# A change to a kernel

A Trainium2 kernel in raw Bass. Each change is traced through the code before it is run; then its result is given, and at the end why.

## The inputs

From the reference program:

~~~python
kernel_name = 'mk_prb_d1_jaxref_r8_18a394'
~~~

The reference program's inputs, by name, type and shape:

~~~text
L0_attn_x: float32 [8, 512, 128]
L0_attn_c_attn_w: float32 [384, 128]
L0_attn_c_attn_b: float32 [384]
L0_attn_q2l_w: float32 [32, 8]
L0_attn_q2l_b: float32 [32]
L0_attn_kv2l_w: float32 [32, 8]
L0_attn_kv2l_b: float32 [32]
L0_attn_l2o_w: float32 [8, 32]
L0_attn_l2o_b: float32 [8]
L0_attn_wqk_w: float32 [32, 32]
L0_attn_wqk_b: float32 [32]
L0_attn_cproj_w: float32 [128, 128]
L0_attn_cproj_b: float32 [128]
L0_ffn_router_w: float32 [7, 128]
L0_ffn_routing_bias: float32 [7]
L0_ffn_sw1: float32 [352, 128]
L0_ffn_sw2: float32 [128, 352]
L0_ffn_sw3: float32 [352, 128]
L0_ffn_ew1: float32 [7, 352, 128]
L0_ffn_ew2: float32 [7, 128, 352]
L0_ffn_ew3: float32 [7, 352, 128]
~~~

## The kernel

This version passes the check below. Parts that the changes do not touch are left out, as marked.

~~~python
import numpy as np
import concourse.bass as bass
from concourse import mybir
from contextlib import ExitStack
F32 = mybir.dt.float32
F32R = mybir.dt.float32r
BF16 = mybir.dt.bfloat16
I32 = mybir.dt.int32
U32 = mybir.dt.uint32
ALU = mybir.AluOpType
ACT = mybir.ActivationFunctionType
AX = mybir.AxisListType
B, T, C = 8, 512, 128
H = 16
HD = C // H
L = 32
I = 352
E = 7
P = 128
N = B * T
NT = N // P
HG = P // L
G_PER_PAIR = H // HG
PAIRS = B // 2
PT = 2 * T
QT = T // P
STEPS = PAIRS * H
GROUPS = STEPS // HG
SLOTS = 6
KROWS = 3 * L
# ... lines 31 to 39 stand in the diff
TT = TC // P
CHUNKS = N // TC
CW = C + 4
YRING = 4
ETILES = NT + E - 1
# ... lines 45 to 50 stand in the diff
    cos = np.repeat(np.cos(ang), 2, axis=1).T
    sin = np.repeat(np.sin(ang), 2, axis=1).T
    sign = np.where(np.arange(L) % 2 == 0, -1.0, 1.0)[:, None]
    mask = np.zeros((P, T), np.float32)
    mask[:, T - P:] = np.where(np.arange(P)[None, :] <= np.arange(P)[:, None], 0.0, MASKED)
    sumsel = np.zeros((P, 2 * YW), np.float32)
    for q in range(4):
        for d in range(YW):
            sumsel[L * q + d, (q // 2) * YW + d] = 1.0
# ... lines 60 to 64 left out
    return {
        "pad": pad,
        "meta": meta,
        "ident": np.eye(P, dtype=np.float32),
# ... lines 69 to 71 left out
        "sumsel": sumsel,
# ... lines 73 to 78 left out
def build(nc, d, out):
    ctx = ExitStack()
    with ctx:
        def keep(name, shape, dt):
            return ctx.enter_context(nc.sbuf_tensor(name, shape, dt))
        def sem(name):
            return ctx.enter_context(nc.semaphore(name))
        bank = [ctx.enter_context(nc.psum_tensor(f"bank{i}", [P, 512], F32)) for i in range(8)]
        xn_rows = nc.dram_tensor("xn_rows", [N, C], F32, kind="Internal").ap()
        sorted_x = nc.dram_tensor("sorted_x", [ETABLE * P, CW], F32, kind="Internal").ap()
        ident = keep("ident_sb", [P, P], F32)
# ... lines 90 to 99 left out
        with attn_stack:
            def sb(name, shape, dt):
                return attn_stack.enter_context(nc.sbuf_tensor(name, shape, dt))
# ... lines 103 to 114 left out
            sumsel = sb("sumsel_sb", [P, 2 * YW], F32)
# ... lines 116 to 124 left out
            prologue(nc, d, bank, sem, ident, xnT, wf, biases, wqk, wqk_b, wvT, wout, const_row, cosr, sinr, mask,
                     sumsel, consts, meta, xn_rows, sorted_x)
            attention(nc, d, bank, sem, sb, shared_in, w13s, w2s, xres, mixed_out, consts, ident, xnT, pos, w_shared,
                      meta, tile_expert, xH, xL, wf, biases, wqk, wqk_b, wvT, wout, const_row, cosr, sinr, mask,
                      sumsel, xn_rows, sorted_x, out)
        experts(nc, d, bank, sem, shared_in, w13s, w2s, mixed_out, ident, xnT, w_shared, tile_expert, sorted_x,
                out)
def prologue(nc, d, bank, sem, ident, xnT, wf, biases, wqk, wqk_b, wvT, wout, const_row, cosr, sinr, mask, sumsel,
# ... lines 133 to 135 left out
    with tmp:
        def sb(name, shape, dt):
            return tmp.enter_context(nc.sbuf_tensor(name, shape, dt))
# ... lines 139 to 175 left out
        with nc.Block() as block:
# ... lines 177 to 228 left out
            def _(pe):
                def transposes(i):
                    for t in range(XB * i, XB * (i + 1)):
# ... lines 232 to 234 left out
                        nc.tensor.transpose(bank[t // 4 % 2][:, P * (t % 4):P * (t % 4 + 1)], x[:, t, :],
                                            ident[:]).then_inc(xt_ready, 1)
                def logits(i):
                    for t in range(XB * i, XB * (i + 1)):
                        if t % 4 == 0:
                            pe.wait_ge(xt_copied, t // 4 + 1)
                        last = nc.tensor.matmul(LG[:, E * t:E * (t + 1)], xnT[:, P * t:P * (t + 1)], routerT[:],
                                                start=True, stop=True, skip_group_check=True)
                    last.then_inc(logits_ready, 1)
# ... lines 244 to 248 left out
                for k in range(4):
                    for g in range(G_PER_PAIR):
                        first, n = k // 2, 2 if k == 2 else 1
                        at = k * G_PER_PAIR + g
                        step = 2 * G_PER_PAIR
                        dst = bank[2][:, at:at + 1] if n == 1 else bank[2][:, at:at + step + 1:step]
                        last = nc.tensor.matmul(dst, spread[:, k, P * g:P * (g + 1)], bqkv[:, first:first + n],
                                                start=True, stop=True, skip_group_check=True)
                last.then_inc(bias_ready, 1)
# ... lines 258 to 266 left out
            def _(dve):
                def norm_stats(i):
                    dve.wait_ge(x_in[i], 16)
                    for t in range(XB * i, XB * (i + 1)):
                        last = nc.vector.bn_stats(stats[:, t, :], x[:, t, :])
                    last.then_inc(stats_ready, 1)
                    dve.wait_ge(stats_ready, i + 1)
                    for t in range(XB * i, XB * (i + 1)):
                        last = nc.vector.bn_aggr(mv[:, t, :], stats[:, t, :])
                    last.then_inc(mean_ready, 1)
# ... lines 277 to 279 left out
                def normalise(i):
                    dve.wait_ge(sd_ready, i + 1)
                    nc.vector.reciprocal(rstd[:, XB * i:XB * (i + 1)], sd[:, XB * i:XB * (i + 1)]
                                         ).then_inc(rstd_ready, 1)
                    dve.wait_ge(rstd_ready, i + 1)
                    for t in range(XB * i, XB * (i + 1)):
                        nc.vector.tensor_scalar(x[:, t, :], x[:, t, :], mv[:, t, 0:1], rstd[:, t:t + 1],
                                                ALU.subtract, ALU.mult).then_inc(xn_ready, 1)
                def fold_rest(k):
                    dve.wait_ge(fold_high, k + 1)
                    nc.vector.tensor_tensor(wf[:, k, 1, :], bank[4 + k][:], wf[:, k, 0, :].bitcast(F32),
                                            ALU.subtract).then_inc(fold_low, 1)
# ... lines 292 to 305 left out
def attention(nc, d, bank, sem, sb, shared_in, w13s, w2s, xres, mixed_out, consts, ident, xnT, pos, w_shared,
              meta, tile_expert, xH, xL, wf, biases, wqk, wqk_b, wvT, wout, const_row, cosr, sinr, mask, sumsel,
              xn_rows, sorted_x, out):
    Kst = sb("Kst", [P, SLOTS, PT], F32R)
    Qst = sb("Qst", [P, SLOTS, PT], F32R)
# ... lines 311 to 313 left out
    dQL = sb("dQL", [P, 2, PT], F32R)
    tk1 = sb("tk1", [P, PT], F32)
# ... lines 316 to 330 stand in the diff
    GC = G_PER_PAIR * C
    kvT = yn_flat[:, 0:GC].rearrange("p (g c) -> p g c", c=C)
# ... lines 333 to 343 left out
    before = sb("before", [P, E], F32)
# ... lines 345 to 350 left out
    posf = sb("posf", [P, NT], F32)
    small = sb("small", [P, NT], F32)
# ... lines 353 to 358 stand in the diff
    prefix_ready, routed, pos_ready = sem("prefix_ready"), sem("routed"), sem("pos_ready")
    meta_set = sem("meta_set")
    set_up = sem("set_up")
    y_clear = sem("y_clear")
    xh_ready, xl_ready = sem("xh_ready"), sem("xl_ready")
    pa_ready, pb_ready, pa_used, pb_used = sem("pa_ready"), sem("pb_ready"), sem("pa_used"), sem("pb_used")
    k_roped, q_roped, kh_ready, kl_ready, qh_ready = (sem("k_roped"), sem("q_roped"), sem("kh_ready"),
# ... lines 366 to 375 stand in the diff
    xres_in, xres_const = sem("xres_in"), sem("xres_const")
    row_in = [sem(f"row_in{i}") for i in range(4)]
    row_sorted = [sem(f"row_sorted{i}") for i in range(4)]
    FIRST, LAST = -2 * HG - 1, STEPS + 1
# ... lines 380 to 387 left out
    def split_pair(n):
        return (n + 9) // H if (n + 9) % H == 0 and (n + 9) // H < PAIRS else None
    def out_part(n):
        pair, part = n // H - 1, n % H - 1
        return (pair, part) if 0 <= pair < PAIRS - 1 and 0 <= part < 4 else (None, None)
# ... lines 393 to 396 left out
    with nc.Block() as block:
        @block.sync
        def _(sp):
# ... lines 400 to 404 left out
            for n in range(FIRST, LAST):
                r = n + 2
                if 0 <= r < NT:
                    if r >= 4:
                        sp.wait_ge(row_sorted[r % 4], 16 * (r // 4))
# ... lines 410 to 422 stand in the diff
                    if h == 0:
                        sp.wait_ge(kh_ready, 2 * G + 2)
                        sp.wait_ge(kl_ready, 2 * G + 2)
# ... lines 426 to 432 stand in the diff
                    for r, (kd, qd) in enumerate(((dKH, dQH), (dKL, dQH), (dKH, dQL))):
                        sp.dma_start(Kst[L * r:L * r + L, slot, :].bitcast(F32),
                                     kd[rows, G % 2, :].bitcast(F32)).then_inc(filled[slot], 16)
                        sp.dma_start(Qst[L * r:L * r + L, slot, :].bitcast(F32),
                                     qd[rows, G % 2, :].bitcast(F32)).then_inc(filled[slot], 16)
                if n % H == 7 and 0 <= n < STEPS:
                    pair = n // H
                    if pair:
                        sp.wait_ge(mixed_out, 16 * pair)
                    sp.dma_start(xres[:], d["x"][PT * pair:PT * (pair + 1), :].rearrange("(t p) c -> p t c", p=P)
                                 ).then_inc(xres_in, 16)
                pair, part = out_part(n)
                if part == 3:
                    sp.wait_ge(o_added, 2 * pair + 2)
                    sp.dma_start(out[PT * pair:PT * (pair + 1), :].rearrange("(t p) c -> p t c", p=P),
                                 xres[:]).then_inc(mixed_out, 16)
            for half in range(2):
                sp.wait_ge(o_added, 2 * (PAIRS - 1) + half + 1)
                rows = slice(PT * (PAIRS - 1) + T * half, PT * (PAIRS - 1) + T * (half + 1))
                sp.dma_start(out[rows, :].rearrange("(t p) c -> p t c", p=P),
                             xres[:, QT * half:QT * (half + 1), :]).then_inc(mixed_out, 16)
            for i in range(4):
                sp.wait_ge(row_sorted[i], 16 * (NT // 4))
        @block.gpsimd
        def _(pool):
# ... lines 458 to 470 stand in the diff
                    pool.wait_ge(pb_used, PB_USES * G + 4)
                    nc.gpsimd.tensor_tensor(tq1[:, T:PT], tq1[:, T:PT], tq2[:, T:PT], ALU.add).then_inc(q_roped, 1)
                if n % H == 11 and 0 <= n < STEPS:
                    pair = n // H
                    pool.wait_ge(xres_in, 16 * (pair + 1))
                    pool.wait_ge(wout_copied, 1)
                    nc.gpsimd.tensor_tensor(xres[:], xres[:], const_row[:].unsqueeze(1).to_broadcast([P, 2 * QT, C]),
                                            ALU.add).then_inc(xres_const, 1)
# ... lines 479 to 486 stand in the diff
                    pair = split_pair(n)
                    if pair is not None and j == 1:
                        pool.wait_ge(xh_ready, pair + 1)
                        nc.gpsimd.tensor_tensor(xL[:], xnT[:, PT * pair:PT * (pair + 1)], xH[:].bitcast(F32),
                                                ALU.subtract).then_inc(xl_ready, 1)
# ... lines 492 to 502 left out
                    if part == 3 and j >= 2:
# ... lines 504 to 509 left out
                        nc.gpsimd.tensor_tensor(dQL[:, G % 2, half], tq2[:, half], dQH[:, G % 2, half].bitcast(F32),
                                                ALU.subtract).then_inc(ql_ready, 1)
                    if part == 2 and j >= 2:
                        half = slice(T * (j - 2), T * (j - 1))
                        pool.wait_ge(kh_ready, 2 * G + j - 1)
                        nc.gpsimd.tensor_tensor(dKL[:, G % 2, half], tk1[:, half], dKH[:, G % 2, half].bitcast(F32),
                                                ALU.subtract).then_inc(kl_ready, 1)
                if 0 <= n < NT:
                    if n == 0:
                        pool.wait_ge(pos_ready, 1)
                        pool.wait_ge(set_up, 2)
# ... lines 521 to 528 left out
        def _(act):
            for n in range(FIRST, LAST):
                if n == ROUTE:
                    act.wait_ge(l_clipped, 1)
                    nc.scalar.activation(pr[:], lg[:], ACT.Exp, scale=-1.0).then_inc(neg_exp, 1)
                G, part = chunk(n)
                for i in range(8):
# ... lines 536 to 554 stand in the diff
                        nc.scalar.copy(ysb[:], Y[:]).then_inc(y_copied, 1)
                    pair, opart = out_part(n)
                    if opart in (0, 2) and i == 6:
                        act.wait_ge(ynT_ready, 2 * pair + opart // 2 + 1)
                        if 2 * pair + opart // 2:
                            act.wait_ge(out_ready, 2 * pair + opart // 2)
                        nc.scalar.copy(yT[:], M[:]).then_inc(ynT_copied, 1)
                    pair = split_pair(n)
                    if pair is not None and i == 2:
                        if pair:
                            act.wait_ge(pa_ready, pa_base(G_PER_PAIR * pair - 1) + 4)
                            act.wait_ge(pb_ready, PB_USES * (G_PER_PAIR * pair - 1) + 4)
                            act.wait_ge(xl_ready, pair)
                        nc.scalar.copy(xH[:], xnT[:, PT * pair:PT * (pair + 1)]).then_inc(xh_ready, 1)
                    if i in (1, 3) and part == 2:
                        f = i // 2
                        act.wait_ge(k_roped, 2 * G + f + 1)
                        if G >= 2 and f == 0:
                            for h in range(HG):
                                m = HG * (G - 2) + h
                                act.wait_ge(filled[m % SLOTS], 96 * (m // SLOTS + 1))
                        nc.scalar.copy(dKH[:, G % 2, T * f:T * (f + 1)], tk1[:, T * f:T * (f + 1)]
# ... lines 577 to 589 left out
                    if part == 3 and i == 7 and G % 2 == 0:
# ... lines 591 to 593 left out
                        nc.scalar.copy(v[:, G // 2 % 2, :, :, 0:HD].rearrange("p t h d -> p (t h) d"),
                                       PA[:].rearrange("p (t d) -> p t d", d=HD)).then_inc(pa_used, 1)
            for half in range(2):
                act.wait_ge(ynT_ready, 2 * (PAIRS - 1) + half + 1)
                if half == 0:
                    act.wait_ge(out_ready, 2 * (PAIRS - 1))
# ... lines 600 to 609 stand in the diff
            def pv(m, js):
                head = m % (2 * HG)
                vs = v[:, m // (2 * HG) % 2].rearrange("p t h c -> p t (h c)")
                at = YW * head - (VW if m % 2 else 0)
                if js[0] == 0:
                    pe.wait_ge(pa_used, v_use(m // HG))
                    if m % 2 == 0:
                        if m:
                            pe.wait_ge(y_copied, m // 2)
                        else:
                            pe.wait_ge(y_clear, 1)
                            pe.wait_ge(set_up, 3)
# ... lines 622 to 631 stand in the diff
                    last.then_inc(pv_done, 1)
            def project(G, part, piece):
                g = G % G_PER_PAIR
# ... lines 635 to 648 left out
            for t in range(NT // 2, NT):
                last = nc.tensor.matmul(LG[:, E * t:E * (t + 1)], xnT[:, P * t:P * (t + 1)], routerT[:],
                                        start=True, stop=True, skip_group_check=True)
            last.then_inc(logits_ready, 1)
            for n in range(FIRST, LAST):
                G, part = chunk(n)
# ... lines 655 to 666 stand in the diff
                                             Kst[0:SROWS, n % SLOTS, T * b + P * j:T * b + P * (j + 1)],
# ... lines 668 to 676 stand in the diff
                            if k >= 2:
                                pe.wait_ge(s_max, k - 1)
                            nc.tensor.matmul(S[b][:, 0:w],
# ... lines 680 to 703 stand in the diff
                        last.then_inc(out_ready, 1)
                        issued["o"] += 1
                    if (part, slot) in PIECES:
                        project(G, *PIECES[part, slot])
                    if part == 3 and slot in (0, 1):
                        f = slot
                        pe.wait_ge(q_roped, 2 * G + f + 1)
                        if f == 0:
                            pe.wait_ge(pa_used, pa_base(G) + 4)
                        else:
# ... lines 714 to 716 left out
                    if part == 3 and slot >= 2 and G % 2 == 0:
                        pe.wait_ge(pa_used, pa_base(G) + 5)
                        for t in range(QT * (slot - 2), QT * (slot - 1)):
                            tok = PT * (G // G_PER_PAIR) + P * t
                            g = G % G_PER_PAIR
                            last = nc.tensor.matmul(PA[:, 2 * HG * HD * t:2 * HG * HD * (t + 1)],
                                                    xnT[:, tok:tok + P],
                                                    wvT[:, HG * HD * g:HG * HD * (g + 2)], start=True, stop=True,
                                                    skip_group_check=True)
                        if slot == 3:
                            last.then_inc(pa_ready, 1)
                if n == FIRST:
                    pe.wait_ge(out_in, 16 * 5)
                    for g in range(G_PER_PAIR):
                        last = nc.tensor.matmul(M[:, 0:C], oproj[:, g, :], kvT[:, g, :], start=(g == 0),
                                                stop=(g == G_PER_PAIR - 1), skip_group_check=True)
                    last.then_inc(m1_ready, 1)
                if n == FIRST + 1:
                    pe.wait_ge(m1_copied, 1)
                    for g in range(G_PER_PAIR):
                        at = 4 * G_PER_PAIR + g
                        last = nc.tensor.matmul(M[:, C:C + 1], oproj[:, g, :], biases[:, at:at + 1],
                                                start=(g == 0), stop=(g == G_PER_PAIR - 1), skip_group_check=True)
                    last.then_inc(o_ready, 1)
                if n == FIRST + 2:
                    pe.wait_ge(o_spread, 2)
                    nc.tensor.matmul(M[:, 2 * C:3 * C], m1T, cprojT, start=True, stop=True, skip_group_check=True)
                    nc.tensor.matmul(M[:, 3 * C:4 * C], o_rep, cprojT, start=True, stop=True,
                                     skip_group_check=True).then_inc(wout_ready, 1)
                if n == ROUTE + 1:
                    pe.wait_ge(onehot_ready, 1)
                    pe.wait_ge(wout_copied, 1)
                    nc.tensor.matmul(M[:, 0:E * NT], tri[:], oh[:].rearrange("p e t -> p (e t)"),
                                     start=True, stop=True, skip_group_check=True)
                    nc.tensor.matmul(M[:, 2 * P:2 * P + E * NT], ones[:], oh[:].rearrange("p e t -> p (e t)"),
# ... lines 752 to 758 stand in the diff
                                                sumsel[:].rearrange("p (b c) -> p b c", b=2), start=True, stop=True,
                                                skip_group_check=True)
                    last.then_inc(z_ready, 1)
                    issued["z"] += 1
            pe.wait_ge(z_used, STEPS // 2)
            pe.wait_ge(pa_used, pa_base(GROUPS))
            pe.wait_ge(pb_used, PB_USES * GROUPS)
            pe.wait_ge(s_max, 8 * STEPS)
            for half in range(2):
                for t in range(QT):
                    last = nc.tensor.transpose((PA, PB)[half][:, P * t:P * (t + 1)],
                                               yn[:, (PAIRS - 1) % 2, QT * half + t, :], ident[:])
                last.then_inc(ynT_ready, 1)
            for half in range(2):
                pe.wait_ge(ynT_copied, 2 * (PAIRS - 1) + half + 1)
                for t in range(QT):
                    last = nc.tensor.matmul(S[half][:, C * t:C * (t + 1)], (yT, tk1)[half][:, P * t:P * (t + 1)],
                                            wout[:], start=True, stop=True, skip_group_check=True)
                last.then_inc(out_ready, 1)
        @block.vector
        def _(dve):
# ... lines 780 to 785 left out
            def choose_expert():
                dve.wait_ge(logits_ready, 3)
                chain(nc.vector.tensor_tensor(lg[:], LG[:, 0:E * NT].rearrange("p (t e) -> p e t", e=E),
                                              router_b[:].unsqueeze(2).to_broadcast([P, E, NT]), ALU.add))
# ... lines 790 to 792 left out
                chain(nc.vector.reciprocal(pr[:], pr[:]))
                chain(nc.vector.tensor_reduce(pm[:], pr[:].rearrange("p e t -> p t e"), AX.X, ALU.max))
                chain(nc.vector.tensor_tensor(oh[:], pr[:], pm[:].unsqueeze(1).to_broadcast([P, E, NT]),
                                              ALU.is_equal))
                chain(nc.vector.tensor_tensor(oh[:], oh[:], rank[:].unsqueeze(2).to_broadcast([P, E, NT]), ALU.mult))
                chain(nc.vector.tensor_reduce(ms[:], oh[:].rearrange("p e t -> p t e"), AX.X, ALU.max))
                nc.vector.tensor_tensor(oh[:], oh[:], ms[:].unsqueeze(1).to_broadcast([P, E, NT]),
# ... lines 800 to 824 left out
            def token_slots():
# ... lines 826 to 833 left out
                chain(nc.vector.tensor_tensor(cum[:], cum[:], oh[:], ALU.mult))
# ... lines 835 to 837 left out
            def rope(G, part, piece):
# ... lines 839 to 852 left out
                if ab == 0:
                    dve.wait_ge(pa_ready, pa_base(G) + 2 * part + f + 1)
                    nc.vector.scalar_tensor_tensor(t1[:, xs], PA[:], bias, cosr[:], ALU.add, ALU.mult
                                                   ).then_inc(pa_used, 1)
                else:
                    dve.wait_ge(pb_ready, PB_USES * G + 2 * part + f + 1)
                    nc.vector.scalar_tensor_tensor(t2[:, xs], PB[:], bias, sinr[:], ALU.add, ALU.mult
                                                   ).then_inc(pb_used, 1)
            for n in range(FIRST, LAST):
# ... lines 862 to 868 left out
                    token_slots()
                G, part = chunk(n)
# ... lines 871 to 881 stand in the diff
                                                       ).then_inc(s_max, 1)
                    pair, opart = out_part(n)
                    if opart in (1, 3) and i == 5:
                        dve.wait_ge(out_ready, 2 * pair + opart // 2 + 1)
                        dve.wait_ge(xres_const, pair + 1)
                        half = xres[:, 2 * (opart - 1):2 * (opart - 1) + QT, :].rearrange("p t c -> p (t c)")
# ... lines 888 to 904 stand in the diff
                if n == FIRST + 1:
                    dve.wait_ge(o_ready, 1)
                    nc.vector.tensor_tensor(o_col, M[:, C:C + 1], out_b, ALU.add).then_inc(o_spread, 1)
                    dve.wait_ge(o_spread, 1)
                    nc.vector.tensor_scalar(o_rep, ones[:], o_col, None, ALU.mult).then_inc(o_spread, 1)
                if n == FIRST + 2:
                    dve.wait_ge(wout_ready, 1)
                    nc.vector.tensor_copy(wout[:], M[:, 2 * C:3 * C])
                    nc.vector.tensor_tensor(const_row[:], M[:, 3 * C:4 * C], cproj_b, ALU.add).then_inc(wout_copied, 1)
                if 0 <= n - 1 < STEPS and n % 2 == 0:
                    m = n - 2
                    Z = M[:, 0:2 * YW * QT].rearrange("p (t h c) -> p t h c", t=2 * QT, h=2)
                    dve.wait_ge(z_ready, n // 2)
                    nc.vector.reciprocal(rz[:], Z[:, :, :, HD]).then_inc(rz_ready, 1)
                    dve.wait_ge(rz_ready, n // 2)
                    pair, head = m // H, m % H
                    if head == 0 and pair >= 2:
                        dve.wait_ge(ynT_ready, 2 * (pair - 1))
                    o = yn[:, pair % 2, :, HD * head:HD * (head + 2)].rearrange("p t (h d) -> p t h d", h=2)
                    nc.vector.tensor_tensor(o, Z[:, :, :, 0:HD], rz[:].unsqueeze(3).to_broadcast([P, 2 * QT, 2, HD]),
                                            ALU.mult).then_inc(z_used, 1)
            dve.wait_ge(xres_const, PAIRS)
            for half in range(2):
                dve.wait_ge(out_ready, 2 * (PAIRS - 1) + half + 1)
                rows = xres[:, QT * half:QT * (half + 1), :].rearrange("p t c -> p (t c)")
                nc.vector.tensor_tensor(rows, rows, S[half][:], ALU.add).then_inc(o_added, 1)
def experts(nc, d, bank, sem, shared_in, w13s, w2s, mixed_out, ident, xnT, w_shared, tile_expert, sorted_x,
            out):
    tmp = ExitStack()
    with tmp:
        def sb(name, shape, dt):
            return tmp.enter_context(nc.sbuf_tensor(name, shape, dt))
# ... lines 937 to 961 left out
        gT_ready, gT_copied, y_ready, y_copied = (sem("gT_ready"), sem("gT_copied"), sem("ye_ready"),
# ... lines 963 to 968 left out
        XT, Y, GT, SY = bank[4], bank[5], bank[6:8], bank[6:8]
# ... lines 970 to 972 left out
        with nc.Block() as block:
# ... lines 974 to 989 left out
            def _(pool):
# ... lines 991 to 996 left out
                for t in range(ETILES):
                    pool.wait_ge(y_copied, t + 1)
# ... lines 999 to 1056 left out
            def _(pe):
# ... lines 1058 to 1061 left out
                def shared_hidden(c):
                    pe.wait_ge(xc_low, c + 1)
                    for k in range(3):
# ... lines 1065 to 1067 left out
                        for half in range(2):
                            cols = slice(half * I + P * k, half * I + P * k + IC[k])
                            last = split_product(bank[2 * (u % 2) + half][0:IC[k], :], w13sH[:, cols],
                                                 w13sL[:, cols], xcH[:, c % 2, :], xcL[:, c % 2, :])
                        last.then_inc(sh_ready, 1)
                def shared_out(c):
# ... lines 1074 to 1076 left out
                    for t in range(TT):
                        for k in range(3):
                            last = nc.tensor.matmul(SY[c % 2][:, C * t:C * (t + 1)],
                                                    hT[0:IC[k], c % 2, k, P * t:P * (t + 1)],
                                                    w2s[0:IC[k], k, :], start=(k == 0), stop=(k == 2),
                                                    skip_group_check=True)
# ... lines 1083 to 1100 left out
                for t in range(ETILES + 2):
                    if t < ETILES:
# ... lines 1103 to 1109 left out
                        for half in range(2):
                            cols = slice(I * half, I * (half + 1))
                            last = split_product(bank[2 * (t % 2) + half][:, 0:I], xsH[:, t % 2, :], xsL[:, t % 2, :],
# ... lines 1113 to 1116 left out
                    if 1 <= t <= ETILES:
# ... lines 1118 to 1123 left out
                        for k in range(3):
                            last = nc.tensor.transpose(GT[u % 2][0:IC[k], P * k:P * (k + 1)],
                                                       gg[:, u % 2, P * k:P * k + IC[k]], ident[:])
                        last.then_inc(gT_ready, 1)
                    if t >= 2:
# ... lines 1129 to 1132 left out
                        for k in range(3):
                            last = nc.tensor.matmul(Y[:, P * (u % 2):P * (u % 2 + 1)], gT[0:IC[k], u % 2, k, :],
# ... lines 1135 to 1138 left out
            def _(dve):
# ... lines 1140 to 1170 left out
                def shared_add(c):
                    dve.wait_ge(so_ready, c + 1)
                    for t in range(TT * c, TT * (c + 1)):
                        last = nc.vector.scalar_tensor_tensor(
# ... lines 1175 to 1255 left out
~~~

## The check

Each version is built for the chip and then run in the instruction-level simulator with its race detector on. The run must end, and the outputs must be finite and agree with the reference within bounds. A version can fail by a data race, a semaphore race, a deadlock, NaN or inf, wrong values, a read of memory that it has not written, or a refusal by the build. The simulator fills memory that was never written with NaN and refuses most reads of bytes that still belong to an earlier tile.

## Change 1, to the kernel above

~~~diff
--- before.py
+++ after.py
@@ -31,9 +31,8 @@
 SROWS = KROWS + 2
 VW = HD + 1
 YW = 2 * VW
-PW = [T, T, T // 2, P]
-POFF = [0, T, 2 * T, 2 * T + T // 2]
-PCOLS = sum(PW)
+PW = [T - P * j for j in range(QT)]
+PCOLS = T + P
 IC = [P, P, I - 2 * P]
 PB_USES = 5
 TC = 512
@@ -45,6 +44,10 @@
 ETABLE = ETILES + 2
 MASKED = -3.0e38
 SCALE = float(L) ** -0.5
+def key_tile(b, slot):
+    return slot if b == 0 else QT - 1 - slot
+def prob_at(b, j):
+    return (j if b == 0 else QT - 1 - j), (0 if 2 * PW[j] < PCOLS else PCOLS - PW[j])
 def shape_constants():
     inv = (1.0 / np.float32(10000.0) ** (np.arange(0, L, 2, dtype=np.float32) / np.float32(L))).astype(np.float32)
     ang = np.outer(np.arange(T, dtype=np.float32), inv).astype(np.float32)
@@ -316,15 +319,14 @@
     tq1 = sb("tq1", [P, PT], F32)
     tk2 = sb("tk2", [P, PT], F32)
     tq2 = sb("tq2", [P, PT], F32)
-    prob = sb("prob", [P, 2, 2, PCOLS], F32)
+    prob = sb("prob", [P, 2, QT, PCOLS], F32)
     v = sb("v", [P, 2, 2 * QT, 2 * HG, YW], F32)
     ysb = sb("ysb", [P, T], F32)
     yn = sb("yn", [P, 2, 2 * QT, C], F32)
     yT = sb("yT", [C, QT * P], F32)
     scratch = sb("scratch", [P, 2, T], BF16)
     mx = sb("mx", [P, 2, 2 * QT], F32)
-    nm = sb("nm", [P, 2, 4 * QT], F32R)
-    nmT = sb("nmT", [4 * QT, 2, P], F32R)
+    mxT = sb("mxT", [2 * QT, 2, 2, P], F32R)
     rz = sb("rz", [P, 2 * QT, 2], F32)
     xrow = sb("xrow", [P, 4, CW], F32)
     yn_flat = yn[:].rearrange("p a t c -> p (a t c)")
@@ -353,6 +355,7 @@
     S = bank[0:2]
     ST = bank[2:4]
     Y, PA, PB, M = bank[4], bank[5], bank[6], bank[7]
+    MXT = M[0:2 * QT, T - P:T]
     l_clipped, neg_exp, onehot_ready = sem("l_clipped"), sem("neg_exp"), sem("onehot_ready")
     out_in, m1_ready, m1_copied, o_ready = sem("out_in"), sem("m1_ready"), sem("m1_copied"), sem("o_ready")
     o_spread, wout_ready, wout_copied = sem("o_spread"), sem("wout_ready"), sem("wout_copied")
@@ -366,10 +369,9 @@
                                                       sem("kl_ready"), sem("qh_ready"))
     ql_ready = sem("ql_ready")
     filled = [sem(f"filled{i}") for i in range(SLOTS)]
-    neg_in = [sem(f"neg_in{i}") for i in range(2)]
+    mx_in = [sem(f"mx_in{i}") for i in range(2)]
     s_ready, s_max = sem("s_ready"), sem("s_max")
-    neg_high, neg_ready, negT_ready, negT_copied = (sem("neg_high"), sem("neg_ready"), sem("negT_ready"),
-                                                    sem("negT_copied"))
+    mxT_ready, mxT_high, mxT_copied = sem("mxT_ready"), sem("mxT_high"), sem("mxT_copied")
     st_ready, exp_done, cut_done, pv_done = sem("st_ready"), sem("exp_done"), sem("cut_done"), sem("pv_done")
     y_copied, z_ready, rz_ready, z_used = sem("y_copied"), sem("z_ready"), sem("rz_ready"), sem("z_used")
     ynT_ready, ynT_copied, out_ready, o_added = sem("ynT_ready"), sem("ynT_copied"), sem("out_ready"), sem("o_added")
@@ -410,13 +412,14 @@
                     sp.dma_start(xrow[:, r % 4, 0:C], xn_rows[P * r:P * (r + 1), :]).then_inc(row_in[r % 4], 16)
                 m = n + 1
                 if 0 <= m < STEPS:
-                    sp.wait_ge(negT_copied, m + 1)
+                    sp.wait_ge(mxT_copied, m + 1)
                     if m < 2:
-                        sp.wait_ge(set_up, 5)
+                        sp.wait_ge(set_up, 3)
                     if m >= SLOTS:
                         sp.wait_ge(st_ready, 8 * (m - SLOTS) + 8)
-                    sp.dma_start(Qst[KROWS:SROWS, m % SLOTS, :].bitcast(F32), nmT[:, m % 2, :].bitcast(F32)
-                                 ).then_inc(neg_in[m % 2], 16)
+                    for hl in range(2):
+                        sp.dma_start(Qst[KROWS + hl:KROWS + hl + 1, m % SLOTS, :].bitcast(F32),
+                                     mxT[:, m % 2, hl, :].bitcast(F32)).then_inc(mx_in[m % 2], 16)
                 m = n + HG
                 if 0 <= m < STEPS:
                     G, h, slot = m // HG, m % HG, m % SLOTS
@@ -426,7 +429,7 @@
                         sp.wait_ge(qh_ready, 2 * G + 2)
                         sp.wait_ge(ql_ready, 2 * G + 2)
                     if m == 0:
-                        sp.wait_ge(set_up, 5)
+                        sp.wait_ge(set_up, 3)
                     if m >= SLOTS:
                         sp.wait_ge(st_ready, 8 * (m - SLOTS) + 8)
                     rows = slice(L * h, L * h + L)
@@ -458,13 +461,11 @@
             for n in range(FIRST, LAST):
                 if n == FIRST + 1:
                     pool.wait_ge(xl_ready, 1)
-                    nc.gpsimd.memset(Kst[KROWS:P, :, :].bitcast(F32), 1.0).then_inc(set_up, 1)
+                    nc.gpsimd.memset(Kst[KROWS:P, :, :].bitcast(F32), -1.0).then_inc(set_up, 1)
                     pool.wait_ge(set_up, 1)
                     nc.gpsimd.memset(xrow[:, :, C + 2:CW], 0.0)
                     nc.gpsimd.memset(v[:, :, :, :, HD:VW], 1.0).then_inc(set_up, 1)
                     nc.gpsimd.memset(v[:, :, :, :, VW:YW], 0.0).then_inc(set_up, 1)
-                    for par in range(2):
-                        nc.gpsimd.memset(prob[:, par, :, POFF[1]:POFF[1] + P], 0.0).then_inc(set_up, 1)
                 G, part = chunk(n)
                 if part == 3:
                     pool.wait_ge(pa_used, pa_base(G) + 4)
@@ -479,8 +480,8 @@
                 for j in range(QT):
                     if 0 <= n < STEPS:
                         pool.wait_ge(exp_done, 8 * n + 2 * j + 2)
-                        at = POFF[j] + (P if j == 1 else 0)
-                        diag = prob[:, n % 2, :, at:at + P]
+                        step = min(PW[j], PCOLS - PW[j])
+                        diag = prob[:, n % 2, j, 0:2 * step].rearrange("p (b k) -> p b k", b=2)[:, :, 0:P]
                         nc.gpsimd.affine_select(out=diag, in_=diag, compare_op=ALU.is_ge, fill=0.0, base=0,
                                                 pattern=[[0, 2], [1, P]], channel_multiplier=-1
                                                 ).then_inc(cut_done, 1)
@@ -536,19 +537,20 @@
                     if 0 <= n < STEPS:
                         if i == 0 and n >= 2:
                             act.wait_ge(pv_done, n - 1)
-                        j, b = i // 2, i % 2
+                        b = i % 2
+                        j = key_tile(b, i // 2)
                         act.wait_ge(st_ready, 8 * n + i + 1)
                         lo, q0 = P * j, min(P * j, T - 2 * P)
-                        at = POFF[j] + (P if j == 1 else 0)
-                        nc.scalar.activation(prob[:, n % 2, b, at:at + T - lo], ST[i % 2][:, lo - q0:T - q0],
+                        cell, at = prob_at(b, j)
+                        nc.scalar.activation(prob[:, n % 2, cell, at:at + PW[j]], ST[i % 2][:, lo - q0:T - q0],
                                              ACT.Exp, scale=SCALE).then_inc(exp_done, 1)
                     m = n + 1
-                    if i == 3 and 0 <= m < STEPS:
-                        act.wait_ge(negT_ready, m + 1)
+                    if i == 1 and 0 <= m < STEPS:
+                        act.wait_ge(mxT_ready, m + 1)
                         if m >= 2:
-                            act.wait_ge(neg_in[m % 2], 16 * (m // 2))
-                        nc.scalar.copy(nmT[:, m % 2, :], M[0:4 * QT, 0:P]).then_inc(negT_copied, 1)
-                    if i == 5 and 0 <= n - 1 < STEPS and n % 2 == 0:
+                            act.wait_ge(mx_in[m % 2], 32 * (m // 2))
+                        nc.scalar.copy(mxT[:, m % 2, 0, :], MXT).then_inc(mxT_high, 1)
+                    if i == 4 and 0 <= n - 1 < STEPS and n % 2 == 0:
                         act.wait_ge(pv_done, n)
                         if n >= 4:
                             act.wait_ge(z_ready, n // 2 - 1)
@@ -600,10 +602,10 @@
                 nc.scalar.copy((yT, tk1)[half][:, 0:T], (PA, PB)[half][:]).then_inc(ynT_copied, 1)
         @block.tensor
         def _(pe):
-            issued = {"neg": 0, "z": 0, "yt": 0, "o": 0}
-            def m_free():
-                for key, s in (("neg", negT_copied), ("z", z_used), ("yt", ynT_copied), ("o", o_added)):
-                    if issued[key]:
+            issued = {"mx": 0, "z": 0, "yt": 0, "o": 0}
+            def m_free(*users):
+                for key, s in (("mx", mxT_copied), ("z", z_used), ("yt", ynT_copied), ("o", o_added)):
+                    if key in users and issued[key]:
                         pe.wait_ge(s, issued[key])
                 if not issued["z"]:
                     pe.wait_ge(pos_ready, 1)
@@ -622,10 +624,11 @@
                 pe.wait_ge(cut_done, 4 * m + js[-1] + 1)
                 for j in js:
                     for b in range(2):
-                        q = 2 * b + j % 2
+                        q = 2 * b + (j in (1, 2))
                         c0 = T - PW[j]
+                        cell, at_p = prob_at(b, j)
                         last = nc.tensor.matmul(Y[L * q:L * q + YW, c0:T], vs[:, QT * b + j, at:at + YW],
-                                                prob[:, m % 2, b, POFF[j]:POFF[j] + PW[j]],
+                                                prob[:, m % 2, cell, at_p:at_p + PW[j]],
                                                 start=(j < 2 and m % 2 == 0), stop=(j >= 2 and m % 2 == 1),
                                                 skip_group_check=True)
                 if js[-1] == QT - 1:
@@ -655,12 +658,12 @@
                 pair, opart = out_part(n)
                 for slot in range(QT):
                     if 0 <= n < STEPS:
-                        j = slot
-                        q0 = min(P * j, T - 2 * P)
                         for b in range(2):
-                            k = 8 * n + 2 * j + b
+                            j = key_tile(b, slot)
+                            q0 = min(P * j, T - 2 * P)
+                            k = 8 * n + 2 * slot + b
                             if slot == 0 and b == 0:
-                                pe.wait_ge(neg_in[n % 2], 16 * (n // 2 + 1))
+                                pe.wait_ge(mx_in[n % 2], 32 * (n // 2 + 1))
                             if k >= 2:
                                 pe.wait_ge(exp_done, k - 1)
                             nc.tensor.matmul(ST[b][:, 0:T - q0],
@@ -668,9 +671,10 @@
                                              Qst[0:SROWS, n % SLOTS, T * b + q0:T * (b + 1)],
                                              start=True, stop=True).then_inc(st_ready, 1)
                     if 0 <= n + 2 < STEPS:
-                        m, q = n + 2, QT - 1 - slot
-                        w = max(P * (q + 1), 2 * P)
+                        m = n + 2
                         for b in range(2):
+                            q = QT - 1 - key_tile(b, slot)
+                            w = max(P * (q + 1), 2 * P)
                             k = 8 * m + 2 * slot + b
                             if slot == 0 and b == 0:
                                 pe.wait_ge(filled[m % SLOTS], 96 * (m // SLOTS + 1))
@@ -680,24 +684,23 @@
                                              Qst[0:KROWS, m % SLOTS, T * b + P * q:T * b + P * (q + 1)],
                                              Kst[0:KROWS, m % SLOTS, T * b:T * b + w],
                                              start=True, stop=True).then_inc(s_ready, 1)
-                    if slot == 1 and 0 <= n + 1 < STEPS:
+                    if slot == 0 and 0 <= n + 1 < STEPS:
                         m = n + 1
-                        pe.wait_ge(neg_ready, m + 1)
-                        m_free()
-                        nc.tensor.transpose(M[0:4 * QT, 0:P], nm[:, m % 2, :].bitcast(F32), ident[:]
-                                            ).then_inc(negT_ready, 1)
-                        issued["neg"] += 1
-                    if slot in (1, 2) and 0 <= n - 1 < STEPS:
-                        pv(n - 1, ((0, 1), (2, 3))[slot - 1])
+                        pe.wait_ge(s_max, 8 * m + 8)
+                        m_free("mx", "yt", "o")
+                        nc.tensor.transpose(MXT, mx[:, m % 2, :], ident[:]).then_inc(mxT_ready, 1)
+                        issued["mx"] += 1
+                    if slot == 1 and 0 <= n - 1 < STEPS:
+                        pv(n - 1, (0, 1, 2, 3))
                     if opart in (0, 2) and slot == 2:
-                        m_free()
+                        m_free("mx", "z", "yt", "o")
                         for t in range(QT):
                             last = nc.tensor.transpose(M[:, P * t:P * (t + 1)], yn[:, pair % 2, 2 * opart + t, :],
                                                        ident[:])
                         last.then_inc(ynT_ready, 1)
                         issued["yt"] += 1
                     if opart in (1, 3) and slot == 2:
-                        m_free()
+                        m_free("mx", "z", "yt", "o")
                         for t in range(QT):
                             last = nc.tensor.matmul(M[:, C * t:C * (t + 1)], yT[:, P * t:P * (t + 1)], wout[:],
                                                     start=True, stop=True, skip_group_check=True)
@@ -752,7 +755,7 @@
                                      start=True, stop=True, skip_group_check=True).then_inc(prefix_ready, 1)
                 if 0 <= n - 1 < STEPS and n % 2 == 0:
                     pe.wait_ge(y_copied, n // 2)
-                    m_free()
+                    m_free("z", "yt", "o")
                     Z = M[:, 0:2 * YW * QT].rearrange("p (b q c) -> p q b c", b=2, q=QT)
                     for q in range(QT):
                         last = nc.tensor.matmul(Z[:, q], ysb[:, P * q:P * (q + 1)],
@@ -871,11 +874,14 @@
                 for i in range(8):
                     if 0 <= n + 2 < STEPS:
                         m = n + 2
-                        b, q = i % 2, QT - 1 - i // 2
+                        b = i % 2
+                        q = QT - 1 - key_tile(b, i // 2)
                         w = P * (q + 1)
                         dve.wait_ge(s_ready, 8 * m + i + 1)
                         if 8 * m + i >= 2:
                             dve.wait_ge(s_max, 8 * m + i - 1)
+                        if i == 0 and m >= 2:
+                            dve.wait_ge(mxT_ready, m - 1)
                         nc.vector.tensor_tensor_reduce(scratch[:, i % 2, 0:w], S[i % 2][:, 0:w], mask[:, T - w:T],
                                                        1.0, MASKED, ALU.add, ALU.max,
                                                        mx[:, m % 2, QT * b + q:QT * b + q + 1]
@@ -888,17 +894,12 @@
                         nc.vector.tensor_tensor(half, half, M[:], ALU.add).then_inc(o_added, 1)
                     if (part, i) in ROPES:
                         rope(G, *ROPES[part, i])
-                if 0 <= n + 2 < STEPS:
-                    m = n + 2
-                    dve.wait_ge(s_max, 8 * m + 8)
-                    if m >= 2:
-                        dve.wait_ge(negT_ready, m - 1)
-                    nc.vector.tensor_scalar(nm[:, m % 2, 0:2 * QT], mx[:, m % 2, :], -1.0, None, ALU.mult
-                                            ).then_inc(neg_high, 1)
-                    dve.wait_ge(neg_high, m + 1)
-                    nc.vector.scalar_tensor_tensor(nm[:, m % 2, 2 * QT:4 * QT], mx[:, m % 2, :], -1.0,
-                                                   nm[:, m % 2, 0:2 * QT].bitcast(F32), ALU.mult, ALU.subtract
-                                                   ).then_inc(neg_ready, 1)
+                    m = n + 1
+                    if i == 1 and 0 <= m < STEPS:
+                        dve.wait_ge(mxT_high, m + 1)
+                        nc.vector.tensor_tensor(mxT[:, m % 2, 1, :], MXT,
+                                                mxT[:, m % 2, 0, :].bitcast(F32), ALU.subtract
+                                                ).then_inc(mxT_copied, 1)
                 if n == FIRST:
                     dve.wait_ge(m1_ready, 1)
                     nc.vector.tensor_copy(m1T, M[:, 0:C]).then_inc(m1_copied, 1)
~~~

### Trace

1. Hunks in order, no judgement.
- Constants: `PW` = [512, 384, 256, 128], `PCOLS` = 640, `POFF` removed; `key_tile` and `prob_at` added.
- Buffers: `prob` becomes [P, 2, 4, 640]; `nm` and `nmT` give way to `mxT` [8, 2, 2, 128].
- PSUM: `MXT` is M (bank 7), partitions 0:8, columns 384:512.
- Semaphores: `neg_*` become `mx_in`, `mxT_ready`, `mxT_high`, `mxT_copied`.
- SP: two one-row DMAs into `Qst`; `set_up` target 3.
- Pool: `Kst` fill is -1.0, the `prob` memsets go, and the `affine_select` view is new.
- ACT: `key_tile` order, `MXT` copy at i = 1, `ysb` copy at i = 4.
- PE: `m_free` takes users, `pv` has new quadrants and is issued once, ST and S follow `key_tile`, the max transpose moves to slot 0.
- DVE: mirrored tile order, a wait on `mxT_ready`, the negation block removed, a subtraction at i = 1.

2. Do the packed `prob` cells overlap? `prob_at` gives starts 128, 256, 0, 0 for j = 0..3. For b = 0: cell 0 128:640, cell 1 256:640, cell 2 0:256, cell 3 0:128. For b = 1: j=0 is cell 3 128:640, j=1 cell 2 256:640, j=2 cell 1 0:256, j=3 cell 0 0:128. Each cell is filled exactly once, with no overlap.

3. Does the mask hit the diagonals? `step` is 128, 256, 256, 128. The view takes columns 0:128 and step:step+128 of cell j. Those are the first 128 columns of both residents in each cell. ACT writes cell `slot` for both halves, because b = 1 uses key 3-slot and cell 3-(3-slot). Pool's wait for `8 * n + 2 * j + 2` covers both. Reuse of the parity waits `pv_done >= n - 1`. Closed.

4. ST and S indices. At n = 0, slot 0, b = 1: j = 3, q0 = 256, and ST[1] gets 256 columns; ACT reads 128:256, width 128 = PW[3]. At slot 3, b = 1: j = 0, 512 columns. For S, b = 1 slot 0 has q = 0 and w = 256 computed, while DVE reads 128 with `mask[:, 384:512]`, the triangular part. PE and DVE use the same q, and `mx` column 4b+q is unique. Waits `exp_done, k - 1` and `s_max, k - 1` still cover the reader of k-2 in that bank.

5. Sign and layout of the maximum. `Kst` rows 96:98 hold -1.0; `Qst` rows hold high and remainder, so the product adds -max. Transposed row 4b+q holds 128 queries, so the partition-major 8 x 128 walk gives column 512b+128q+i of one `Qst` row. The element count is 1024 on both sides.

6. Are the DMA counts right? Each step adds 2 x 16 = 32 to `mx_in[m % 2]`. PE waits 32 at n = 0 and 1, 64 at n = 2 and 1024 at n = 63. The next same-parity DMA is issued only after `mxT_copied`, which follows the ACT copy that waited 32*(m//2). Two steps of one parity are never in flight together, so only both DMAs meet the full count. DVE's row follows `mxT_high`, so it also follows the old DMA read.

7. `set_up` now totals 3 (Kst, ones, zeros). SP waits 3, PE's `pv` waits 3, and Pool waits 2 at n = 0. All are reachable. No unwritten `prob` column is read, since `pv` reads exactly PW[j] columns at `at_p`.

8. `pv` on Y: previously j = 1 covered all 512 columns with zeros in front. Now j = 1 starts at column 128 of quadrant 2b+1. Who writes columns 0:128 there before `nc.scalar.copy(ysb[:], Y[:])`? No matmul does. `pe.wait_ge(y_clear, 1)` gates the first `pv`, but the clearing instruction is left out. The matmuls fill only 18 of each 32 rows while the full-height copy feeds `sumsel`, so the other rows already relied on that clear. With a whole-bank clear, the columns stay zero, because nothing printed in attention writes them later.

9. Accumulation: even m, j = 0 starts quadrant 2b over 0:512; j = 1 starts 2b+1 over 128:512. Then j = 2 adds at 256:512 to 2b+1 and j = 3 at 384:512 to 2b. Both land on set columns. Each `first_mm` belongs to its own quadrant, so it clears no other group. `sumsel` sums the two quadrants of b.

10. Deadlock? At n = 10, PE slot 0 waits `s_max >= 96`, meaning step 11, which DVE finished in iteration 9. The transpose gives `mxT_ready` 12; ACT i = 1 needs only slot 0's ST; DVE i = 1 needs ACT; SP in iteration 10 sends step 11, needed by PE at n = 11. Start: n = -1 gives m = 0 and waits `s_max >= 8`, from DVE n = -2. End: n = 62 sends step 63. `pv(n - 1)` at slot 1 waits for all four cuts of the previous step, which depend on ACT's previous iteration. ACT i = 4 waits `pv_done >= n`, issued at PE slot 1. Rope tables are left out; the added DVE wait needs no PE instruction after slot 0 of its iteration. No cycle appears.

11. `mx` reuse: DVE at m >= 2 waits `mxT_ready >= m - 1`, so the old transpose has read it. PE reads after all eight maxima.

12. Operands: the transpose is fp32 [128, 8] to PSUM [8, 128], 4-byte. DVE's subtraction has one PSUM and one SBUF input, both at partition 0, so it obeys the one-PSUM-input rule in the Trainium skill's page on PSUM. The storage: `prob` falls from 5632 to 5120 floats, more than `mxT` adds.

13. M without mutual waits: `m_free("mx", "yt", "o")` skips z, and Z's `m_free("z", "yt", "o")` skips mx. Z occupies columns 0:144, MXT 384:512, so no bytes are shared. The routing prefixes do reach column 480, but `pos_ready` is still waited before the first Z is issued. The full-width users still wait for everyone.

14. Is the bank itself ordered? Take n = 11. DVE at the end of iteration 10 reads Z; PE slot 0 of n = 11 waits only for maxima queued before those reads, then writes MXT. Nothing orders the two. The Trainium skill's PSUM page says such engines collide on one bank and quadrant even at disjoint columns. This is a real chip exposure. Whether the race detector works by bank or by bytes is not stated for this case.

15. The passing code gives a hint: `Y[:, P * (u % 2):P * (u % 2 + 1)]` in `experts` alternates two quarters of a single bank. That layout serves little purpose unless one quarter is written while the other is read, though its wait is left out. It suggests, without proving, that disjoint columns are accepted.

16. Weighing: packing, maxima, counts, accumulation and waits agree. The riskiest new access is the `MXT` transpose beside Z. Disjoint columns close it by bytes, but no wait closes it by bank. The second dependence is the unseen Y clear. The forecast is a pass, with a bank-level race as the main alternative.

Verdict before the run: it passes the check (chance of passing: 66 in 100).

### Result

The version failed with a data race.

~~~text
PsumBankConflict: PSUM bank conflict (core 0): PE WRITE(bank7) and the earlier DVE READ(bank7) both use PSUM bank 7, partitions 0-31, and nothing orders them: the earlier instruction is DVE instruction #258 and engine PE is only synchronized with DVE instructions through #257.
Prior Instruction I-8520 : DVE Reciprocal wait:S[z_ready]>=1 out=[dt.float32@rz_set:[[16, 128], [1, 16]]] in=[dt.float32@bank7_set+8:[[512, 128], [9, 16]]]  update:S[rz_ready]++1
Current Instruction I-4360 :  PE Matmult wait:S[mxT_copied]>=4 out=[dt.float32@bank7_set+384:[[512, 8], [1, 128]]] in=[dt.float32@ident_sb_set:[[128, 128], [1, 128]], dt.float32@mx_set:[[16, 128], [1, 8]]] start_tensor_calc=True stop_tensor_calc=True is_transpose=True tile_size=(128, 32) tile_position=(0, 0)  update:S[mxT_ready]++1
~~~

## Trying a fix

Step 14 found it: PE I-4360, the MXT transpose after `mxT_copied` 4, against DVE Reciprocal #258, the Z read at `z_ready` 1, on bank 7; PE knows DVE through #257. The transpose needs `z_used`; mirrored, Z needs `mxT_copied` before overwriting beside MXT reads.

~~~diff
--- before.py
+++ after.py
@@ -688,5 +688,5 @@
                         m = n + 1
                         pe.wait_ge(s_max, 8 * m + 8)
-                        m_free("mx", "yt", "o")
+                        m_free("mx", "z", "yt", "o")
                         nc.tensor.transpose(MXT, mx[:, m % 2, :], ident[:]).then_inc(mxT_ready, 1)
                         issued["mx"] += 1
@@ -756,5 +756,5 @@
                 if 0 <= n - 1 < STEPS and n % 2 == 0:
                     pe.wait_ge(y_copied, n // 2)
-                    m_free("z", "yt", "o")
+                    m_free("mx", "z", "yt", "o")
                     Z = M[:, 0:2 * YW * QT].rearrange("p (b q c) -> p q b c", b=2, q=QT)
                     for q in range(QT):
~~~

The transpose of iteration n now follows the Z reads that end iteration n - 1, and Z follows the subtraction at i = 1, which itself follows the ACT copy. Both waits point backwards in the order of events, so no cycle appears, and no count changes. The remaining risk is a hidden second fault: the left-out clear of `Y`, the unseen rope tables, or the one-row DMAs. These weigh less than the cured ordering. Chance of passing: 83 in 100.

The patched version passed the check.

The pass confirms that waiting for `z_used` before the `MXT` transpose cures the reported race. That the added `mxT_copied` wait before `Z` was needed is not proven alone; it repeats earlier order except at n = 62. The transpose gives up its overlap with the `Z` reads, since all four users are again awaited. A direct `z_used` wait before the transpose would serve too. The patched version was not run on a chip.

## Why change 1 failed

The Trainium skill's PSUM page decides the case: two engines on one bank and 32-partition quadrant must be kept apart by a semaphore, even at disjoint columns. Before the change, `m_free()` waited for every user of M already issued, `z_used` included. A chip would be exposed too: that page measured `PSUM_COLLISION` and wrong reads when such a write and read overlap. Whether these two overlap in time is not run.

The trace in hindsight. Step 14 had the fault and the rule, yet the verdict went the other way. Step 15 set it aside because `Y[:, P * (u % 2):P * (u % 2 + 1)]` in `experts` alternates two quarters of a bank; that assumed a concurrent read and write which no printed line shows. The changed `m_free` was itself evidence, since it dropped waits that the passing kernel had. The message shows the gap of step 14 at n = 3: `mxT_copied` 4 belongs to the transpose of step 4, and the maxima it awaits all come before the `Z` reads that end iteration 2.

Step 13 checked bytes only and missed the reverse pair. For most steps the S waits on `s_max` place DVE's `MXT` read before `Z`. At n = 62 no S is issued, and `m_free("z", "yt", "o")` omits `mxT_copied`, so `Z` likely races that read (not run). The patched version waits for it.

Step 12's space remark is false: `prob` sheds 512 floats and `mxT` adds 512, which is equal and not less; the net saving is only the 288 floats of the removed `nm` and `nmT`.

To carry over. When a change lets users of one PSUM bank skip each other's waits because their columns differ, check each cross-engine pair by bank and 32-partition quadrant, and test whether the remaining semaphore targets cover the other engine's last access, read or write.
